# A change to a kernel

A Trainium2 kernel in Tile. Each change is traced through the code before it is run; then its result is given, and at the end why.

## The inputs

The reference program's inputs, by name, type and shape:

~~~text
x: float32 [2708, 128]
adj: float32 [2708, 2708]
L0_gnn_W: float32 [128, 128]
L0_gnn_b: float32 [128]
L1_gnn_W: float32 [128, 128]
L1_gnn_a: float32 [1, 256]
L2_gnn_weight: float32 [128, 128]
L2_gnn_bias: float32 [128]
L3_gnn_node_weight: float32 [256, 128]
L3_gnn_node_bias: float32 [128]
L3_gnn_edge_weight: float32 [128, 128]
L3_gnn_edge_bias: float32 [128]
~~~

## The kernel

This version passes the check below. Parts that the changes do not touch are left out, as marked.

~~~python
import itertools
import math
from contextlib import ExitStack, contextmanager, nullcontext
import concourse.bass as bass
import concourse.tile as tile
from concourse import mybir
from concourse.masks import make_identity
from concourse._compat import with_exitstack
F32 = mybir.dt.float32
F16 = mybir.dt.float16
BF16 = mybir.dt.bfloat16
F32R = mybir.dt.float32r
I32 = mybir.dt.int32
AF = mybir.ActivationFunctionType
ALU = mybir.AluOpType
AX = mybir.AxisListType
N = 2708
F = 128
P = 128
NT = (N + P - 1) // P
NP = NT * P
BW = 512
NB = (N + BW - 1) // BW
KH = NT // 2
HALF = N // 2
SAMPLES = (1, 2, 3)
NS = len(SAMPLES) * P
CAP = 126
FIRST = NS // P
GM = 26
SENTINEL = 1.0e29
EMPTY = -1.0e5
RC_MAX = 10.0
MAXNORM = 1.0 - 0.004
MIN_NORM = 1e-15
MIN_NORM2 = 1e-30
LN_EPS = 1e-5
ATANH_MAX = 0.5 * math.log((1.0 + MAXNORM) / (1.0 - MAXNORM))
def rows(t):
    return min(P, N - t * P)
def width(b):
    return min(BW, N - b * BW)
def tiles(b):
    return range(b * (BW // P), min(NT, (b + 1) * (BW // P)))
@with_exitstack
# ... lines 46 to 62 left out
):
    nc = tc.nc
    const = ctx.enter_context(tc.tile_pool(name="const", bufs=1))
    col = ctx.enter_context(tc.tile_pool(name="col", bufs=1))
    psum = ctx.enter_context(tc.tile_pool(name="psum", bufs=1, space=bass.MemoryType.PSUM))
    ident = const.tile([P, P], F32, tag="ident", name="ident")
    make_identity(nc, ident)
    ones = const.tile([P, P], F32, tag="ones", name="ones")
    nc.gpsimd.memset(ones, 1.0)
    mean_w = const.tile([P, P], F32, tag="mean_w", name="mean_w")
    nc.gpsimd.memset(mean_w, 1.0 / F)
    centre_w = const.tile([P, P], F32, tag="centre_w", name="centre_w")
    nc.gpsimd.tensor_sub(centre_w, ident, mean_w)
    mean_to = const.tile([P, 4, 4], F32, tag="mean_to", name="mean_to")
# ... lines 77 to 79 left out
    eps_c = const.tile([P, 1], F32, tag="eps", name="eps_c")
    nc.gpsimd.memset(eps_c, LN_EPS)
    one_c = const.tile([P, 1], F32, tag="one", name="one_c")
    nc.gpsimd.memset(one_c, 1.0)
    ones_b = const.tile([P, P], BF16, tag="ones_b", name="ones_b")
    nc.gpsimd.memset(ones_b, 1.0)
    upper = const.tile([P, P], BF16, tag="upper", name="upper")
# ... lines 87 to 90 left out
    iota_i = const.tile([P, P], I32, tag="iota_i", name="iota_i")
    def iota(name, n, base, step, channel, dt=F32):
        nc.gpsimd.iota(iota_i[:, :n], pattern=[[step, n]], base=base, channel_multiplier=channel)
        t = const.tile([P, n], dt, tag=name, name=name)
        nc.gpsimd.tensor_copy(t, iota_i[:, :n])
        return t
# ... lines 97 to 102 left out
    valid = const.tile([P, NT], F32, tag="valid", name="valid")
    nc.gpsimd.tensor_scalar(valid, node_z, 0.0, None, op0=ALU.is_lt)
    pad_big = const.tile([P, NT], F32, tag="pad_big", name="pad_big")
    nc.gpsimd.tensor_scalar(pad_big, node_z, 0.0, None, op0=ALU.is_ge)
    nc.gpsimd.tensor_scalar(pad_big, pad_big, 1.0e30, None, op0=ALU.mult)
    neg_sum = const.tile([P, NB * NB], F32, tag="neg_sum", name="neg_sum")
    nc.gpsimd.memset(neg_sum, 0.0)
    row_sum = const.tile([P, NT], F32, tag="row_sum", name="row_sum")
    x = const.tile([P, NP], F32, tag="x", name="x")
    nc.gpsimd.memset(x[:, N:], 0.0)
    def load_const(src, shape, name):
        t = const.tile(shape, F32, tag=name, name=name)
        nc.scalar.dma_start(out=t, in_=src)
        return t
# ... lines 117 to 119 left out
    w1ext = const.tile([P, F + 2], F32, tag="w1ext", name="w1ext")
# ... lines 121 to 123 left out
    w2T_s, b2_s, b3n_s, b3e_s = (const.tile([P, F], F32, tag=n, name=n) for n in ("w2T_s", "b2_s", "b3n_s", "b3e_s"))
    w3_s = const.tile([P, 3 * F], F32, tag="w3_s", name="w3_s")
    def load_later():
        nc.scalar.dma_start(out=w2T_s, in_=w2T)
        nc.scalar.dma_start(out=b2_s, in_=b2.partition_broadcast(P))
        nc.scalar.dma_start(out=w3_s[:, :F], in_=w3e)
        nc.scalar.dma_start(out=w3_s[:, F : 2 * F], in_=w3n[:F, :])
        nc.scalar.dma_start(out=w3_s[:, 2 * F :], in_=w3n[F:, :])
        nc.scalar.dma_start(out=b3n_s, in_=b3n.partition_broadcast(P))
        nc.scalar.dma_start(out=b3e_s, in_=b3e.partition_broadcast(P))
    def centre(w, n, name):
        m = const.tile([P, n], F32, tag=name, name=name)
        nc.vector.tensor_reduce(m, w, AX.X, ALU.add)
        nc.vector.tensor_scalar(m, m, 1.0 / F, None, op0=ALU.mult)
        nc.vector.tensor_tensor(w, w, m.unsqueeze(2).to_broadcast([P, n, F]), op=ALU.subtract)
    centre(w0T_s.unsqueeze(1), 1, "w0_m")
    def acc_tile(b, name):
        return psum.tile([P, BW], F32, tag=f"acc{b}", name=name)
    def ps_tile(name):
        return psum.tile([P, BW], F32, tag="ps", name=name, bufs=2)
    pools = {}
    PE, ACT, DVE = mybir.EngineType.PE, mybir.EngineType.Activation, mybir.EngineType.DVE
    latest = {}
    @contextmanager
    def queued(*engines):
        traced = nc.cur_bb.bb.instructions
        n = len(traced)
        with ExitStack() as st:
            for e in engines:
                if e in latest:
                    st.enter_context(tc.issue_after(latest[e]))
            yield
        for i in traced[n:]:
            if i.engine in engines:
                latest[i.engine] = i
    def big_tile(tag, name, node_major=True, bufs=1):
        shape = [P, NT, F] if node_major else [P, NP]
        return pools["big"].tile(shape, F32, tag=tag, name=name, bufs=bufs)
    def bslice(b):
        return slice(b * BW, b * BW + width(b))
    def stream_pool():
        return tc.tile_pool(name="stream", bufs=3)
    def a_row(pool, k):
        t = pool.tile([P, N], F32, tag="as", name=f"as{k}")
        nc.sync.dma_start(out=t[: rows(k), :], in_=adjT[k * P : k * P + rows(k), :])
        return t
    def column_sums(dst, sq, b, w_col):
        for t in tiles(b):
            o = t * P - b * BW
            nc.tensor.matmul(dst[:, t : t + 1], lhsT=sq[:, o : o + P], rhs=w_col, start=True, stop=True)
    def square_block(src, b, name):
        sq = pools["blk"].tile([P, BW], F32, tag="sq", name=name)
        w = width(b)
        if w % P:
            nc.gpsimd.memset(sq[:, w : len(tiles(b)) * P], 0.0)
        nc.scalar.activation(sq[:, :w], src, AF.Square)
        return sq
    def bcast_block(src, b, name):
        ps = ps_tile(name)
        for t in tiles(b):
            o = t * P - b * BW
            nc.tensor.transpose(ps[:, o : o + P], src[:, t : t + 1].to_broadcast([P, P]), ident)
        return ps
    def spread(ps, src, b):
        for i, t in enumerate(tiles(b)):
            nc.tensor.transpose(ps[:, i * P : (i + 1) * P], src[:, i : i + 1].to_broadcast([P, P]), ident)
        return ps
    def norm_wide(pv, s, b, out, sq, r):
        w = width(b)
        nc.scalar.activation(sq[:, :w], s, AF.Square)
        nc.tensor.matmul(pv[:, :w], lhsT=mean_w, rhs=sq[:, :w], start=True, stop=True)
        nc.scalar.activation(r[:, :w], pv[:, :w], AF.Sqrt, bias=eps_c)
        nc.vector.reciprocal(r[:, :w], r[:, :w])
        nc.vector.tensor_mul(out, s, r[:, :w])
    def node_major_products(rhs, n, evict):
        per = BW // n
# ... lines 200 to 211 left out
    def layernorm(s, emit=None):
        st = acc_tile(0, "ln_st")
# ... lines 214 to 220 left out
        rstd = col.tile([P, NT], F32, tag="rstd", name="rstd")
# ... lines 222 to 230 left out
    def c_tile(name, n=NT):
        return col.tile([P, n], F32, tag=name, name=name)
    def clipped_norm(name, src, n=NT):
        t = c_tile(name, n)
        nc.vector.tensor_scalar(t, src, MIN_NORM2, None, op0=ALU.max)
        nc.scalar.activation(t, t, AF.Sqrt)
        return t
    def proj_scale(name, norm, n=NT):
        t = c_tile(name, n)
        nc.vector.tensor_scalar(t, norm, MAXNORM, None, op0=ALU.max)
        nc.vector.reciprocal(t, t)
        nc.vector.tensor_scalar(t, t, MAXNORM, None, op0=ALU.mult)
        return t
# ... lines 244 to 263 left out
    def divided(name, a, b, n=NT):
        t = c_tile(name, n)
        nc.vector.reciprocal(t, b)
        nc.vector.tensor_mul(t, a, t)
        return t
    def multiplied(name, a, b, n=NT):
        t = c_tile(name, n)
        nc.vector.tensor_mul(t, a, b)
        return t
    y = const.tile([P, F], F32, tag="y", name="y")
    y2 = c_tile("y2", 1)
    bsum = const.tile([P, F], F32, tag="bsum", name="bsum")
    w2ext = const.tile([P, F + 1], F32, tag="w2ext", name="w2ext")
    def prepare_rest():
        ysq = const.tile([P, F], F32, tag="ysq", name="ysq")
        nc.vector.tensor_mul(ysq, b2_s, b2_s)
        nc.vector.tensor_reduce(y2, ysq, AX.X, ALU.add)
        bn = clipped_norm("bn", y2, 1)
        bt = c_tile("bt", 1)
        nc.scalar.activation(bt, bn, AF.Tanh)
        bs = multiplied("bs", divided("bq", bt, bn, 1), proj_scale("bp", bt, 1), 1)
        nc.vector.tensor_scalar(y, b2_s, bs, None, op0=ALU.mult)
        nc.vector.tensor_mul(ysq, y, y)
        nc.vector.tensor_reduce(y2, ysq, AX.X, ALU.add)
        nc.vector.tensor_copy(w2ext[:, :F], w2T_s)
        nc.vector.tensor_mul(ysq, w2T_s, y)
        nc.vector.tensor_reduce(w2ext[:, F:], ysq, AX.X, ALU.add)
        nc.vector.tensor_add(bsum, b3n_s, b3e_s)
        centre(w3_s.rearrange("p (n f) -> p n f", f=F), 3, "w3_m")
        centre(bsum.unsqueeze(1), 1, "bs_m")
    def dense_attention(u_sb, xw_d, rc, w_row, w_col):
        with tc.tile_pool(name="l1", bufs=2) as lp, tc.tile_pool(name="slices", bufs=NT) as slp:
            xw = big_tile("z1", "xw_again")
            nc.sync.dma_start(out=xw, in_=xw_d.rearrange("(t p) f -> p t f", p=P))
            steps = [(b, j) for b in range(NB) for j in range(NT)]
            den, den_t, rb = {}, {}, {}
            slices, uacc = {}, {}
            def leaky_exp(t):
                nc.vector.scalar_tensor_tensor(t, t, 0.01, t, op0=ALU.mult, op1=ALU.max)
                nc.scalar.activation(t, t, AF.Exp)
            def prepare(i):
                b, j = steps[i]
                w, jw = width(b), rows(j)
                if j == 0:
                    pr = ps_tile(f"rb{b}")
# ... lines 309 to 311 left out
                    rb[b] = lp.tile([P, BW], F32, tag="rb", name=f"rb{b}")
# ... lines 313 to 317 left out
                d = lp.tile([P, NT, P], F32, tag="den", name=f"den{i}")
# ... lines 319 to 322 left out
                dt = lp.tile([P, BW], F32, tag="den_t", name=f"den_t{i}")
# ... lines 324 to 326 left out
            def numerator(i):
# ... lines 328 to 331 left out
                for k in range(NT):
                    kw = rows(k)
                    if j == 0:
                        slices[k] = slp.tile([P, BW], F32, tag="sl", name=f"sl{b}_{k}")
# ... lines 336 to 339 left out
                att = lp.tile([P, BW], F32, tag="att", name=f"att{i}")
                inv = lp.tile([P, BW], F32, tag="inv", name=f"inv{i}")
# ... lines 342 to 349 left out
            def aggregate(i, att):
# ... lines 351 to 357 left out
                if j == NT - 1:
                    ut = lp.tile([P, BW], F32, tag="ut", name=f"ut{b}", bufs=1)
# ... lines 360 to 375 left out
    def general_rest(u_sb):
        with stream_pool() as sp, tc.tile_pool(name="l3", bufs=1) as l3:
# ... lines 378 to 400 left out
            tmp = big_tile("z2", "l2_tmp")
            def evict_mx(t0, m, ps):
                nc.vector.tensor_copy(mx[:, t0 : t0 + m, :], ps)
                nc.scalar.activation(tmp[:, t0 : t0 + m, :], ps, AF.Square)
# ... lines 405 to 458 left out
            su = ps_tile("su")
# ... lines 460 to 489 left out
            nd = [l3.tile([P, NT, 3, F], BF16, tag=f"nd{n}", name=f"nd{n}") for n in range(n_mask)]
            def evict_p(t0, m, ps):
                nc.vector.tensor_copy(edge[:, t0 : t0 + m, :], ps[:, :, :F])
                for n in range(n_mask):
                    rest = pools["blk"].tile([P, F], F32, tag="rest", name=f"rest{t0}_{n}", bufs=3)
                    for u in range(m):
                        part = ps[:, u, (n + 1) * F : (n + 2) * F]
                        dst = nd[n][:, t0 + u]
                        nc.scalar.copy(dst[:, 0, :], part)
                        nc.vector.tensor_sub(rest, part, dst[:, 0, :])
                        nc.scalar.copy(dst[:, 1, :], rest)
                        nc.vector.tensor_sub(dst[:, 2, :], rest, dst[:, 1, :])
            node_major_products(w3_s, 3 * F, evict_p)
            acc = [acc_tile(b, f"a3_{b}") for b in range(NB)]
            for k in range(NT):
# ... lines 505 to 507 left out
                for n in range(n_mask):
                    m = l3.tile([P, N], BF16, tag=f"mask{n}", name=f"mask{n}_{k}", bufs=1)
# ... lines 510 to 512 left out
                dg = pools["blk"].tile([P, P], F32, tag="dg", name=f"dg{k}")
# ... lines 514 to 544 left out
    e1_l, e2_l, gj_l, occ_l = (col.tile([P, GM], F32, tag=n, name=n) for n in ("e1_l", "e2_l", "gj_l", "occ_l"))
    inval = col.tile([P, GM], F32, tag="inval", name="inval")
    row_i = col.tile([P, 2, GM], I32, tag="row_i", name="row_i")
    xw_i = col.tile([P, GM], I32, tag="xw_i", name="xw_i")
    flag_i = col.tile([1, 1], I32, tag="flag_i", name="flag_i")
    sc = col.tile([P, GM], F32, tag="sc", name="sc")
    bi = col.tile([P, GM], F32, tag="bi", name="bi")
    def group_matrix(dst, g):
        pg = ps_tile(f"gb{g}")
        nc.tensor.transpose(pg[:, :P], gj_l[:, g : g + 1].to_broadcast([P, P]), ident)
        nc.scalar.activation(dst[:, g, 2:], pg[:, 2:P], AF.Relu, scale=sc[:, g : g + 1], bias=bi[:, g : g + 1])
    rc = col.tile([P, NT, 2], F32, tag="rc", name="rc")
    rcl = col.tile([P, 2, NT], F32, tag="rcl", name="rcl")
    cmp_v = col.tile([P, 2, NT], F32, tag="cmp_v", name="cmp_v")
    samples = col.tile([P, NS], F32, tag="samples", name="samples")
    w_first = samples.rearrange("p (g j) -> p g j", j=P)
    counts = col.tile([P, 2, NS], BF16, tag="counts", name="counts")
    nc.gpsimd.memset(counts, 0.0)
    counted = col.tile([P, 2, NT + 1], F32, tag="counted", name="counted")
    nc.gpsimd.memset(counted[:, :, 0:1], 0.0)
    xw = const.tile([P, NT, F], F32, tag="xw", name="xw")
    xw_d = tc.dram_tile([NP, F], F32, name="xw_d")
    w_col = w1ext[:, F : F + 1]
    w_row = w1ext[:, F + 1 : F + 2]
    def prepare_finish():
        pw = ps_tile("pw")
        nc.tensor.matmul(pw[:, :2], lhsT=w1T_s, rhs=a1_s, start=True, stop=True)
        nc.vector.tensor_copy(w1ext[:, F : F + 2], pw[:, :2])
        centre(w1ext[:, :F].unsqueeze(1), 1, "w1_m")
        pb0 = ps_tile("pb0")
        nc.tensor.matmul(pb0[:, :1], lhsT=centre_w, rhs=b0_s, start=True, stop=True)
        nc.vector.tensor_copy(b0_s, pb0[:, :1])
    late = ctx.enter_context(tc.tile_pool(name="late", bufs=1))
    q_b = late.tile([P, NP], F32, tag="q_b", name="q_b")
    ut = late.tile([P, NP], F32, tag="ut", name="ut")
    ctx_keep = ctx.enter_context(ExitStack())
    keep = ctx_keep.enter_context(tc.tile_pool(name="keep", bufs=1))
# ... lines 582 to 592 left out
    def fetch_next():
        while True:
            if not waiting:
                waiting.extend(itertools.islice(fetches, 1))
            if not waiting:
                return
            d, c = waiting[0]
            if c == NB - 1:
                t = thin_place((0, 1, 2, 0)[d], f"B{d}_{c}")
            elif free_places:
                held.setdefault(d, []).append(free_places.pop(0))
                t = big_place(held[d][-1], f"B{d}_{c}")
            else:
                return
            waiting.pop()
            kept[d, c] = fill_tile(t, d, c)
# ... lines 609 to 639 left out
    def fill_tile(t, d, c):
        w = width(c)
        k0 = d * BW
        full = width(d) // P
        nc.sync.dma_start(
            out=t[:, :full, :w],
            in_=adjT[k0 : k0 + full * P, bslice(c)].rearrange("(t p) c -> p t c", p=P),
        )
        if full < len(tiles(d)):
            nc.gpsimd.memset(t[:, full, :w], 0.0)
            nc.sync.dma_start(out=t[: N - k0 - full * P, full, :w], in_=adjT[k0 + full * P :, bslice(c)])
        return t
    def big_place(i, name):
        if i == 11:
            return ut[:, : 4 * BW].rearrange("p (t c) -> p t c", c=BW)
        return keep.tile([P, 4, BW], F32, tag=f"place{i}", name=name)
    def thin_place(i, name, nt=4):
        return keep.tile([P, nt, width(NB - 1)], F32, tag=f"thin{i}", name=name)
    with tc.tile_pool(name="tri", bufs=1) as tp:
# ... lines 659 to 662 left out
        acc = [acc_tile(b, f"a0_{b}") for b in range(NB)]
        begun = set()
        def load_tile(d, c):
            name = f"A{d}_{c}"
            if c == NB - 1 and d not in (2, 3):
                t = thin_place(min(d, d % 2 + 2), name, len(tiles(d)))
            elif d < c:
                t = tp.tile([P, 4, BW], F32, tag="up", name=name, bufs=3)
            elif d < NB - 1:
                t = big_place(places[d, c], name)
            else:
                t = keep.tile([P, 2, BW], F32, tag="last", name=name, bufs=NB - 1)
            return fill_tile(t, d, c)
# ... lines 676 to 730 left out
        def row_products(c):
            for e in range(c + 1):
                multiply(c, e, kept[c, e])
        def centred(blocks):
            for b in blocks:
                w, cs = width(b), bslice(b)
                xc = ps_tile(f"xc{b}")
                nc.tensor.matmul(xc[:, :w], lhsT=centre_w, rhs=x[:, cs], start=True, stop=True)
                nc.scalar.copy(x[:, cs], xc[:, :w])
        works = {}
        def cuts(c):
            return [(i, i * P, min(P, width(c) - i * P)) for i in range(len(tiles(c)))]
        def node_span(c):
            return slice(tiles(c)[0], tiles(c)[-1] + 1)
        def last_products(c, part):
            with queued(PE):
                if part == 0 and c >= NB - 2:
                    unit(c)
                todo = [(d, k) for d in range(NB - 2, NB) if d >= c for k in tiles(d)]
                for d, k in todo[2 * part : 2 * part + 2]:
                    multiply(d, c, kept[d, c], [k])
        def degree_rows(c):
            w = width(c)
            works[c] = tp.tile([P, 4, BW], F32, tag="up", name=f"work{c}", bufs=3)
            with queued(PE):
                pd = spread(ps_tile(f"db{c}"), dcol[:, node_span(c)], c)
            with queued(ACT):
                nc.scalar.copy(works[c][:, 0, :w], pd[:, :w])
        def summed_up(c):
            w, cs = width(c), bslice(c)
            dw, s, sq = (works[c][:, i, :w] for i in range(3))
            with queued(DVE):
                nc.vector.tensor_mul(s, acc[c][:, :w], dw)
                nc.vector.scalar_tensor_tensor(s, s, b0_s, x[:, cs], op0=ALU.add, op1=ALU.add)
            with queued(ACT):
                nc.scalar.activation(sq, s, AF.Square)
        def norm_roots(c):
# ... lines 768 to 780 left out
            r = col.tile([4, P], F32, tag="norm_r", name=f"norm_r{c}", bufs=2)
# ... lines 782 to 848 left out
        def count(c, a=0, b=8):
            with queued(DVE):
                for t, i in itertools.islice(itertools.product(tiles(c), range(2)), a, b):
                    nc.vector.scalar_tensor_tensor(
                        counts[:, i, :],
                        samples,
                        cmp_v[:, i, t : t + 1],
                        counts[:, i, :],
                        op0=ALU.is_gt,
                        op1=ALU.add,
                        accum_out=counted[:, i, t + 1 : t + 2],
                    )
# ... lines 861 to 863 left out
        def check(d, c, t):
            nt, w = len(tiles(d)), width(c)
            with tc.issue_after(rooted[0]) if rooted else nullcontext():
                checks[d, c] = nc.scalar.activation(
                    below[:, :nt, :w],
                    t[:, :nt, :w],
                    AF.Relu,
                    scale=-1.0,
                    accum_out=neg_sum[:, NB * c + d : NB * c + d + 1],
                ).ins
        rooted = []
        for c in range(NB):
# ... lines 876 to 896 left out
            for d in range(NB - 2, NB):
                check(d, c, at[d])
            if c < 2:
                centred(range(3 * c, 3 * c + 3))
# ... lines 901 to 908 left out
        fetch_next()
# ... lines 910 to 946 left out
    with ctx_keep:
# ... lines 948 to 954 left out
        with tc.tile_pool(name="sort", bufs=1) as st_p:
            def srt(shape, name, dt=F32, bufs=1, tag=None):
                return st_p.tile(shape, dt, tag=tag or name, name=name, bufs=bufs)
# ... lines 958 to 1154 left out
    def grouped_attention(u_sb):
        adj_h = adjT.rearrange("k (h w) -> (k h) w", h=2)
        chunks = [(0, BW), (BW, 2 * BW), (2 * BW, HALF)]
        with tc.tile_pool(name="main", bufs=1) as mp:
            w_all = mp.tile([P, GM, P], F32, tag="w_all", name="w_all")
            xw_g = mp.tile([P, GM, F], F32, tag="xw_g", name="xw_g")
            nc.vector.tensor_copy(w_all[:, FIRST:, 0], sc[:, FIRST:])
            nc.vector.tensor_copy(w_all[:, FIRST:, 1], bi[:, FIRST:])
            def group_xw(g):
                nc.gpsimd.indirect_dma_start(
                    out=xw_g[:, g, :],
                    out_offset=None,
                    in_=xw_d,
                    in_offset=bass.IndirectOffsetOnAxis(ap=xw_i[:, g : g + 1], axis=0),
                )
            def node_major_u(t):
                pu = ps_tile(f"pu{t}")
                kw = rows(t)
                nc.tensor.transpose(pu[:, :P], ut[:, t * P : (t + 1) * P], ident)
                nc.vector.tensor_scalar(u_sb[:kw, t, :], pu[:kw, :P], e2[:kw, t : t + 1], None, op0=ALU.mult)
            nc.gpsimd.memset(ut[:, N:], 0.0)
            for h in range(2):
# ... lines 1177 to 1180 left out
                def gather(g):
                    gat[g] = mp.tile([P, HALF], F32, tag="gat", name=f"gat{h}_{g}", bufs=4)
                    return nc.gpsimd.indirect_dma_start(
                        out=gat[g],
                        out_offset=None,
                        in_=adj_h,
                        in_offset=bass.IndirectOffsetOnAxis(ap=row_i[:, h, g : g + 1], axis=0),
                    )
                def aggregate(g, att):
                    for c, (ca, cb) in enumerate(chunks):
                        nc.tensor.matmul(
                            uacc[c][:, : cb - ca],
                            lhsT=xw_g[:, g, :],
                            rhs=att[:, ca:cb],
                            start=(g == 0),
                            stop=(g == GM - 1),
                        )
# ... lines 1198 to 1204 left out
                for g in range(GM):
# ... lines 1206 to 1215 left out
                    ln_n = mp.tile([P, HALF], F32, tag="ln_n", name=f"ln{h}_{g}", bufs=2)
                    att = mp.tile([P, HALF], F32, tag="att", name=f"att{h}_{g}", bufs=3)
# ... lines 1218 to 1221 left out
                    for c, (ca, cb) in enumerate(chunks):
                        tag, nb = num_tags[(3 * g + c) % 5]
                        num = psum.tile([P, BW], F32, tag=tag, name=f"num{h}_{g}_{c}", bufs=nb)
# ... lines 1225 to 1246 left out
    def fast_rest(u_sb, pieces, scratch_pool, blk):
        rot = {"n": 0}
        def scratch(name):
            tag, nb = (("acc3", 1), ("ps", 2), ("acc4", 1), ("ps", 2), ("acc5", 1))[rot["n"] % 5]
            rot["n"] += 1
            return psum.tile([P, BW], F32, tag=tag, name=name, bufs=nb)
        def small(name, n):
            return scratch_pool.tile([P, n], F32, tag=name, name=name)
        def tile_span(b):
            return tiles(b)[0], tiles(b)[-1] + 1
        def product(weights, b, name):
            w = width(b)
            acc = psum.tile([P, BW], F32, tag=f"acc{b % 3}", name=name)
            for i in range(2):
                pc = pieces(b, i)
                for t in range(KH):
                    k = i * KH + t
                    kw = rows(k)
                    nc.tensor.matmul(
                        acc[:, :w],
                        lhsT=weights[:kw, k, :],
                        rhs=pc[:kw, t, :w],
                        start=(k == 0),
                        stop=(k == NT - 1),
                    )
            return acc
        def feature_sums(sq, b, name, w_col):
            st = scratch(name)
            column_sums_at(st, sq, b, w_col)
            return st
        def column_sums_at(st, sq, b, w_col, at=0):
            for i, t in enumerate(tiles(b)):
                nc.tensor.matmul(
                    st[:, at + i : at + i + 1], lhsT=sq[:, i * P : (i + 1) * P], rhs=w_col, start=True, stop=True
                )
        def atanh(name, z, n):
            lg = small(name + "l", n)
            nc.vector.tensor_scalar(lg, z, -1.0, 1.0, op0=ALU.mult, op1=ALU.add)
            nc.vector.reciprocal(lg, lg)
            nc.vector.scalar_tensor_tensor(lg, z, 1.0, lg, op0=ALU.add, op1=ALU.mult)
            nc.scalar.activation(lg, lg, AF.Ln)
            w = small(name + "w", n)
            nc.vector.tensor_mul(w, z, z)
            ser = small(name + "s", n)
            nc.vector.tensor_scalar(ser, w, 1.0 / 19.0, None, op0=ALU.mult)
            for d in (17, 15, 13, 11, 9, 7, 5, 3):
                nc.vector.scalar_tensor_tensor(ser, ser, 1.0 / d, w, op0=ALU.add, op1=ALU.mult)
            nc.vector.scalar_tensor_tensor(ser, ser, 1.0, z, op0=ALU.add, op1=ALU.mult)
            nc.vector.scalar_tensor_tensor(ser, z, 0.3, ser, op0=ALU.is_lt, op1=ALU.mult)
            nc.vector.tensor_scalar(w, z, 0.3, 0.5, op0=ALU.is_ge, op1=ALU.mult)
            nc.vector.tensor_mul(lg, lg, w)
            nc.vector.tensor_add(ser, ser, lg)
            return ser
        sums = scratch_pool.tile([P, 3, NT], F32, tag="sums", name="sums")
        var, mx2, mxy = sums[:, 0, :], sums[:, 1, :], sums[:, 2, :]
        rstd = scratch_pool.tile([P, NT], F32, tag="rstd", name="rstd1")
        mx = q_b.rearrange("p (t f) -> p t f", f=F)
        h = mx
        def after_attention(b, acc):
            w, cs = width(b), bslice(b)
            ta, tb = tile_span(b)
            n = tb - ta
            s = blk.tile([P, BW], F32, tag="s", name=f"s1_{b}")
            nc.vector.tensor_add(s[:, :w], acc[:, :w], x[:, cs])
            st = feature_sums(square_block(s[:, :w], b, f"asq{b}"), b, f"st1_{b}", mean_w[:, 0:1])
            nc.vector.tensor_copy(var[:, ta:tb], st[:, :n])
            nc.scalar.activation(rstd[:, ta:tb], st[:, :n], AF.Sqrt, bias=eps_c)
            nc.vector.reciprocal(rstd[:, ta:tb], rstd[:, ta:tb])
            pr = spread(scratch(f"pr{b}"), rstd[:, ta:tb], b)
            nc.vector.tensor_mul(x[:, cs], s[:, :w], pr[:, :w])
            for t0 in range(ta, tb, 2):
                pm = scratch(f"mx{t0}")
                for i in range(2):
                    nc.tensor.matmul(
                        pm[:, i * (F + 1) : (i + 1) * (F + 1)],
                        lhsT=x[:, (t0 + i) * P : (t0 + i + 1) * P],
                        rhs=w2ext,
                        start=True,
                        stop=True,
                    )
                pv = pm[:, : 2 * (F + 1)].rearrange("p (t f) -> p t f", f=F + 1)
                nc.scalar.copy(mx[:, t0 : t0 + 2, :], pv[:, :, :F])
                nc.vector.tensor_copy(mxy[:, t0 : t0 + 2], pv[:, :, F])
            for i, t in enumerate(tiles(b)):
                junk = blk.tile([P, F], F32, tag="junk", name=f"junk{t}")
                nc.scalar.activation(junk, mx[:, t, :], AF.Square, accum_out=mx2[:, t : t + 1])
        def hyperbolic(q, ta, tb):
            n = tb - ta
            def T(name):
                return small(f"{name}_{q}", n)
            def stt(o, i0, sc, i1, op0, op1):
                nc.vector.scalar_tensor_tensor(o, i0, sc, i1, op0=op0, op1=op1)
            v, m2, my, r = var[:, ta:tb], mx2[:, ta:tb], mxy[:, ta:tb], rstd[:, ta:tb]
            nr = scratch_pool.tile([P, 2, n], F32, tag=f"nr_{q}", name=f"nr_{q}")
# ... lines 1341 to 1346 left out
            inv = scratch_pool.tile([P, 2, n], F32, tag=f"inv_{q}", name=f"inv_{q}")
# ... lines 1348 to 1391 left out
            for i, t in enumerate(range(ta, tb)):
                yt = blk.tile([P, F], F32, tag="yt", name=f"yt{t}")
# ... lines 1394 to 1396 left out
        for b in range(NB):
            after_attention(b, product(u_sb, b, f"a1_{b}"))
            if b in spans:
                hyperbolic(b, *spans[b])
        edge = ut.rearrange("p (t f) -> p t f", f=F)
        node = scratch_pool.tile([P, NT, 2, F], F32R, tag="node", name="node")
        def after_hyperbolic(b, acc):
            w, cs = width(b), bslice(b)
            ta, tb = tile_span(b)
            n = tb - ta
            s = blk.tile([P, BW], F32, tag="s", name=f"s2_{b}")
            su = scratch(f"su{b}")
            column_sums_at(su, square_block(acc[:, :w], b, f"usq{b}"), b, ones[:, 0:1])
            nc.vector.tensor_scalar(s[:, :w], acc[:, :w], 0.0, None, op0=ALU.max)
            column_sums_at(su, square_block(s[:, :w], b, f"rsq{b}"), b, ones[:, 0:1], at=n)
            nr = small("unr", 8)
            inv = small("uinv", 8)
            nc.vector.tensor_scalar(nr[:, : 2 * n], su[:, : 2 * n], MIN_NORM2, None, op0=ALU.max)
            nc.scalar.activation(nr[:, : 2 * n], nr[:, : 2 * n], AF.Sqrt)
            nc.vector.reciprocal(inv[:, : 2 * n], nr[:, : 2 * n])
            g = small("g", 4)
            nc.vector.tensor_scalar(g[:, :n], inv[:, :n], ATANH_MAX, 1.0, op0=ALU.mult, op1=ALU.min)
            nc.vector.tensor_mul(g[:, :n], g[:, :n], nr[:, n : 2 * n])
            nc.scalar.activation(g[:, :n], g[:, :n], AF.Tanh)
            nc.vector.scalar_tensor_tensor(
                g[:, :n], g[:, :n], MAXNORM, inv[:, n : 2 * n], op0=ALU.min, op1=ALU.mult
            )
            pg = spread(scratch(f"pg{b}"), g, b)
            nc.vector.tensor_mul(s[:, :w], s[:, :w], pg[:, :w])
            nc.vector.tensor_add(s[:, :w], s[:, :w], x[:, cs])
            pm = scratch(f"mean{b}")
            nc.tensor.matmul(pm[:, :w], lhsT=mean_w, rhs=s[:, :w], start=True, stop=True)
            nc.vector.tensor_sub(s[:, :w], s[:, :w], pm[:, :w])
            norm_wide(scratch(f"var2_{b}"), s[:, :w], b, x[:, cs], blk.tile([P, BW], F32, tag="sq", name=f"wsq2_{b}"), blk.tile([P, BW], F32, tag="rs", name=f"rs2_{b}"))
            for t0 in range(ta, tb, 2):
                pp = scratch(f"pp{t0}")
                for i in range(2):
                    nc.tensor.matmul(
                        pp[:, i * 2 * F : (i + 1) * 2 * F],
                        lhsT=x[:, (t0 + i) * P : (t0 + i + 1) * P],
                        rhs=w3_s[:, : 2 * F],
                        start=True,
                        stop=True,
                    )
                pv = pp.rearrange("p (t n f) -> p t n f", t=2, f=F)
                nc.scalar.copy(edge[:, t0 : t0 + 2, :], pv[:, :, 0, :])
                dst = node[:, t0 : t0 + 2]
                nc.scalar.copy(dst[:, :, 0, :], pv[:, :, 1, :])
                nc.vector.tensor_sub(dst[:, :, 1, :], pv[:, :, 1, :], dst[:, :, 0, :].bitcast(F32))
        for b in range(NB):
            after_hyperbolic(b, product(h, b, f"a2_{b}"))
        for b in range(NB):
            w, cs = width(b), bslice(b)
            acc = psum.tile([P, BW], F32, tag=f"acc{b % 3}", name=f"a3_{b}")
            for i in range(2):
                pc = pieces(b, i)
                for ma, mb in ((0, 6), (6, KH)):
                    mask = scratch_pool.tile([P, 6, BW], F32R, tag="mask", name=f"mask{b}_{i}_{ma}", bufs=2)
                    last = i == 1 and mb == KH
                    mf = mb - 1 if last else mb
                    nc.vector.tensor_scalar(
                        mask[:, : mf - ma, :w], pc[:, ma:mf, :w], 0.0, None, op0=ALU.is_gt
                    )
                    if last:
                        kw = rows(NT - 1)
                        nc.vector.tensor_scalar(
                            mask[:kw, mf - ma, :w], pc[:kw, mf, :w], 0.0, None, op0=ALU.is_gt
                        )
                    for t in range(ma, mb):
                        k = i * KH + t
                        kw = rows(k)
                        nc.tensor.matmul(
                            acc[:, :w],
                            lhsT=edge[:kw, k, :],
                            rhs=pc[:kw, t, :w],
                            start=(k == 0),
                            stop=False,
                            skip_group_check=True,
                        )
                        for j in range(2):
                            nc.tensor.matmul(
                                acc[:, :w],
                                lhsT=node[:kw, k, j, :],
                                rhs=mask[:kw, t - ma, :w],
                                start=False,
                                stop=(k == NT - 1 and j == 1),
                                skip_group_check=True,
                            )
                        if k in tiles(b):
                            o = k * P - b * BW
                            dg = blk.tile([P, P], F32, tag="dg", name=f"dg{k}")
                            nc.vector.tensor_mul(dg[:kw, :kw], pc[:kw, t, o : o + kw], ident[:kw, :kw])
                            nc.tensor.matmul(
                                acc[:, o : o + kw],
                                lhsT=bsum[:kw, :],
                                rhs=dg[:kw, :kw],
                                start=False,
                                stop=False,
                                skip_group_check=True,
                            )
            s = blk.tile([P, BW], F32, tag="s", name=f"s3_{b}")
            nc.vector.scalar_tensor_tensor(s[:, :w], x[:, cs], 2.0, acc[:, :w], op0=ALU.mult, op1=ALU.add)
            ob = blk.tile([P, BW], F32, tag="ob", name=f"ob{b}")
            norm_wide(scratch(f"var3_{b}"), s[:, :w], b, ob[:, :w], blk.tile([P, BW], F32, tag="sq", name=f"wsq3_{b}"), blk.tile([P, BW], F32, tag="rs", name=f"rs3_{b}"))
            nc.sync.dma_start(out=outT[:, cs], in_=ob[:, :w])
    flag = nc.values_load(flag_i, min_val=0, max_val=1)
    with tc.If(flag > 0) as cmp:
        with tc.tile_pool(name="any", bufs=1) as any_p, tc.tile_pool(name="blk", bufs=2) as blk:
            pools["big"] = any_p
            pools["blk"] = blk
            u_sb = big_tile("z2", "u_any")
            dense_attention(u_sb, xw_d, rc, w_row, w_col)
            general_rest(u_sb)
    with cmp.Else():
        nc.scalar.preload_act_table_set("natural_log_exp_and_others")
        with tc.tile_pool(name="cb_a", bufs=2) as cb_a:
            u_sb = xw
            grouped_attention(u_sb)
            with (
                tc.tile_pool(name="cb_b", bufs=1) as cb_b,
                tc.tile_pool(name="rest", bufs=1) as rest_p,
                tc.tile_pool(name="blk2", bufs=2) as blk2,
            ):
                pools["blk"] = blk2
                count = {"n": 0}
                def pieces(b, i):
                    n = count["n"]
                    count["n"] += 1
                    pool = cb_b if n % 3 == 2 else cb_a
                    t = pool.tile([P, KH, BW], F32, tag="cb", name=f"cb{n}")
                    w, cs = width(b), bslice(b)
                    full = KH - i
                    k0 = i * KH * P
                    if n < 3:
                        with tc.issue_after(marks["begun"]):
                            nc.gpsimd.memset(t[:, :, 0:1], 0.0)
                    nc.sync.dma_start(
                        out=t[:, :full, :w],
                        in_=adjT[k0 : k0 + full * P, cs].rearrange("(t p) c -> p t c", p=P),
                    )
                    if i:
                        nc.sync.dma_start(out=t[: rows(NT - 1), full, :w], in_=adjT[k0 + full * P :, cs])
                    return t
                fast_rest(u_sb, pieces, rest_p, blk2)
def kernel(**inputs):
    import numpy as _np
    import concourse.bacc as _bacc
    import concourse.tile as _tile
    from concourse import mybir as _mybir
    from concourse.bass_utils import run_bass_kernel_spmd as _run
    a = {name: _np.asarray(v) for name, v in inputs.items()}
    laid = {
        "xT": a["x"].T,
        "adjT": a["adj"].T,
        "w0T": a["L0_gnn_W"].T,
        "b0": a["L0_gnn_b"].reshape(F, 1),
        "w1": a["L1_gnn_W"],
        "w1T": a["L1_gnn_W"].T,
        "a1": a["L1_gnn_a"].reshape(2, F).T,
        "w2T": a["L2_gnn_weight"].T,
        "b2": a["L2_gnn_bias"],
        "w3n": a["L3_gnn_node_weight"],
        "b3n": a["L3_gnn_node_bias"],
        "w3e": a["L3_gnn_edge_weight"],
        "b3e": a["L3_gnn_edge_bias"],
    }
    nc = _bacc.Bacc("TRN2", target_bir_lowering=False, num_devices=1)
    arrays, args = {}, []
    for name, v in laid.items():
        v = _np.ascontiguousarray(v)
        arrays[f"in_{name}_dram"] = v
        args.append(nc.dram_tensor(f"in_{name}_dram", v.shape, _mybir.dt.from_np(v.dtype), kind="ExternalInput").ap())
    args.append(nc.dram_tensor("out_0_dram", (F, N), _mybir.dt.float32, kind="ExternalOutput").ap())
    with _tile.TileContext(nc) as tc:
        kernel_body(tc, *args)
    r = _run(nc, [arrays], core_ids=[0])
    return _np.ascontiguousarray(r.results[0]["out_0_dram"].T)
~~~

## The check

Each version is built for the chip and then run in the instruction-level simulator with its race detector on. The run must end, and the outputs must be finite and agree with the reference within bounds. A version can fail by a data race, a semaphore race, a deadlock, NaN or inf, wrong values, a read of memory that it has not written, or a refusal by the build. The simulator fills memory that was never written with NaN and refuses most reads of bytes that still belong to an earlier tile. Tile gives a tile its slot at its first write; tiles of one tag take their slots in the order in which the code first writes them, while other ready work may be reordered; a deadlock over slots is found when the kernel is built.

## Change 1, to the kernel above

~~~diff
--- before.py
+++ after.py
@@ -105,6 +105,14 @@
     pad_big = const.tile([P, NT], F32, tag="pad_big", name="pad_big")
     nc.gpsimd.tensor_scalar(pad_big, node_z, 0.0, None, op0=ALU.is_ge)
     nc.gpsimd.tensor_scalar(pad_big, pad_big, 1.0e30, None, op0=ALU.mult)
+    sel = const.tile([P, 4], F32R, tag="sel", name="sel")
+    sel_f = const.tile([P, 4], F32, tag="sel_f", name="sel_f")
+    nc.gpsimd.memset(sel_f, 0.0)
+    for i in range(4):
+        nc.gpsimd.memset(sel_f[32 * i : 32 * i + 2, i : i + 1], 1.0)
+    nc.gpsimd.tensor_copy(sel, sel_f)
+    odd = const.tile([P, 1], F32, tag="odd", name="odd")
+    sign = const.tile([P, 1], F32, tag="sign", name="sign")
     neg_sum = const.tile([P, NB * NB], F32, tag="neg_sum", name="neg_sum")
     nc.gpsimd.memset(neg_sum, 0.0)
     row_sum = const.tile([P, NT], F32, tag="row_sum", name="row_sum")
@@ -289,6 +297,8 @@
         nc.vector.tensor_mul(ysq, w2T_s, y)
         nc.vector.tensor_reduce(w2ext[:, F:], ysq, AX.X, ALU.add)
         nc.vector.tensor_add(bsum, b3n_s, b3e_s)
+        nc.vector.tensor_reduce(odd, ident.rearrange("p (a b) -> p b a", b=2)[:, 1, :], AX.X, ALU.add)
+        nc.vector.tensor_scalar(sign, odd, -2.0, 1.0, op0=ALU.mult, op1=ALU.add)
         centre(w3_s.rearrange("p (n f) -> p n f", f=F), 3, "w3_m")
         centre(bsum.unsqueeze(1), 1, "bs_m")
     def dense_attention(u_sb, xw_d, rc, w_row, w_col):
@@ -564,6 +574,7 @@
     nc.gpsimd.memset(counted[:, :, 0:1], 0.0)
     xw = const.tile([P, NT, F], F32, tag="xw", name="xw")
     xw_d = tc.dram_tile([NP, F], F32, name="xw_d")
+    diag_d = tc.dram_tile([N, 1], F32, name="diag_d")
     w_col = w1ext[:, F : F + 1]
     w_row = w1ext[:, F + 1 : F + 2]
     def prepare_finish():
@@ -906,6 +917,7 @@
                 prepare_finish()
         with tc.issue_after(scaled), tc.issue_after(rooted[0]):
             prepare_rest()
+        nc.sync.dma_start(out=diag_d, in_=bass.AP(tensor=adjT.tensor, offset=0, ap=[[N + 1, N], [1, 1]]))
         fetch_next()
         degree_rows(0)
         degree_rows(1)
@@ -1279,6 +1291,43 @@
                 nc.tensor.matmul(
                     st[:, at + i : at + i + 1], lhsT=sq[:, i * P : (i + 1) * P], rhs=w_col, start=True, stop=True
                 )
+        def group_sums(st, at, sq, b, w_cols):
+            for i in range(len(tiles(b))):
+                nc.tensor.matmul(
+                    st[32 * i : 32 * i + 32, at : at + P],
+                    lhsT=w_cols[:, :32],
+                    rhs=sq[:, i * P : (i + 1) * P],
+                    start=True,
+                    stop=True,
+                )
+        def group_spread(name, r, b):
+            n = len(tiles(b))
+            two = blk.tile([P, P], F32R, tag="two", name=f"two_{name}", bufs=3)
+            nc.scalar.activation(two[: 32 * n, :], r, AF.Copy, scale=sign[: 32 * n, :])
+            nc.vector.scalar_tensor_tensor(
+                two[: 32 * n, :], r, odd[: 32 * n, :], two[: 32 * n, :].bitcast(F32), op0=ALU.mult, op1=ALU.add
+            )
+            ps = scratch(name)
+            for i in range(n):
+                nc.tensor.matmul(
+                    ps[:, i * P : (i + 1) * P],
+                    lhsT=sel[: 32 * n, i : i + 1].to_broadcast([32 * n, P]),
+                    rhs=two[: 32 * n, :],
+                    start=True,
+                    stop=True,
+                )
+            return ps
+        def group_roots(name, st, b):
+            n = 32 * len(tiles(b))
+            r = blk.tile([P, P], F32, tag="gr", name=name)
+            nc.scalar.activation(r[:n, :], st[:n, :P], AF.Sqrt, bias=eps_c[:n, :])
+            nc.vector.reciprocal(r[:n, :], r[:n, :])
+            return r[:n, :]
+        def norm_groups(q, s, b, out):
+            st = scratch(f"st_{q}{b}")
+            group_sums(st, 0, square_block(s, b, f"sq_{q}{b}"), b, mean_w)
+            pr = group_spread(f"pr_{q}{b}", group_roots(f"gr_{q}{b}", st, b), b)
+            nc.vector.tensor_mul(out, s, pr[:, : width(b)])
         def atanh(name, z, n):
             lg = small(name + "l", n)
             nc.vector.tensor_scalar(lg, z, -1.0, 1.0, op0=ALU.mult, op1=ALU.add)
@@ -1308,11 +1357,22 @@
             n = tb - ta
             s = blk.tile([P, BW], F32, tag="s", name=f"s1_{b}")
             nc.vector.tensor_add(s[:, :w], acc[:, :w], x[:, cs])
-            st = feature_sums(square_block(s[:, :w], b, f"asq{b}"), b, f"st1_{b}", mean_w[:, 0:1])
+            asq = square_block(s[:, :w], b, f"asq{b}")
+            if b == NB - 1:
+                st = feature_sums(asq, b, f"st1_{b}", mean_w[:, 0:1])
+            else:
+                sg = scratch(f"sg{b}")
+                group_sums(sg, 0, asq, b, mean_w)
+                v4 = blk.tile([P, P], F32, tag="v4", name=f"v4_{b}")
+                nc.vector.tensor_copy(v4, sg[:, :P])
+                pr = group_spread(f"pr{b}", group_roots(f"gr{b}", sg, b), b)
+                st = scratch(f"st1_{b}")
+                nc.tensor.matmul(st[:, :4], lhsT=v4, rhs=ident[:, ::32], start=True, stop=True)
             nc.vector.tensor_copy(var[:, ta:tb], st[:, :n])
             nc.scalar.activation(rstd[:, ta:tb], st[:, :n], AF.Sqrt, bias=eps_c)
             nc.vector.reciprocal(rstd[:, ta:tb], rstd[:, ta:tb])
-            pr = spread(scratch(f"pr{b}"), rstd[:, ta:tb], b)
+            if b == NB - 1:
+                pr = spread(scratch(f"pr{b}"), rstd[:, ta:tb], b)
             nc.vector.tensor_mul(x[:, cs], s[:, :w], pr[:, :w])
             for t0 in range(ta, tb, 2):
                 pm = scratch(f"mx{t0}")
@@ -1405,29 +1465,29 @@
             ta, tb = tile_span(b)
             n = tb - ta
             s = blk.tile([P, BW], F32, tag="s", name=f"s2_{b}")
+            if w % P:
+                nc.gpsimd.memset(s[:, w : n * P], 0.0)
             su = scratch(f"su{b}")
-            column_sums_at(su, square_block(acc[:, :w], b, f"usq{b}"), b, ones[:, 0:1])
+            group_sums(su, 0, square_block(acc[:, :w], b, f"usq{b}"), b, ones)
             nc.vector.tensor_scalar(s[:, :w], acc[:, :w], 0.0, None, op0=ALU.max)
-            column_sums_at(su, square_block(s[:, :w], b, f"rsq{b}"), b, ones[:, 0:1], at=n)
-            nr = small("unr", 8)
-            inv = small("uinv", 8)
-            nc.vector.tensor_scalar(nr[:, : 2 * n], su[:, : 2 * n], MIN_NORM2, None, op0=ALU.max)
-            nc.scalar.activation(nr[:, : 2 * n], nr[:, : 2 * n], AF.Sqrt)
-            nc.vector.reciprocal(inv[:, : 2 * n], nr[:, : 2 * n])
-            g = small("g", 4)
-            nc.vector.tensor_scalar(g[:, :n], inv[:, :n], ATANH_MAX, 1.0, op0=ALU.mult, op1=ALU.min)
-            nc.vector.tensor_mul(g[:, :n], g[:, :n], nr[:, n : 2 * n])
-            nc.scalar.activation(g[:, :n], g[:, :n], AF.Tanh)
-            nc.vector.scalar_tensor_tensor(
-                g[:, :n], g[:, :n], MAXNORM, inv[:, n : 2 * n], op0=ALU.min, op1=ALU.mult
-            )
-            pg = spread(scratch(f"pg{b}"), g, b)
+            group_sums(su, 2 * P, s, b, mean_w)
+            group_sums(su, P, square_block(s[:, :w], b, f"rsq{b}"), b, ones)
+            pm = group_spread(f"mean{b}", su[: 32 * n, 2 * P : 3 * P], b)
+            nr = blk.tile([P, 2 * P], F32, tag="unr", name=f"unr{b}", bufs=1)[: 32 * n]
+            inv = blk.tile([P, 2 * P], F32, tag="uinv", name=f"uinv{b}", bufs=1)[: 32 * n]
+            g = blk.tile([P, P], F32, tag="ug", name=f"ug{b}", bufs=1)[: 32 * n]
+            nc.vector.tensor_scalar(nr, su[: 32 * n, : 2 * P], MIN_NORM2, None, op0=ALU.max)
+            nc.scalar.activation(nr, nr, AF.Sqrt)
+            nc.vector.reciprocal(inv, nr)
+            nc.vector.tensor_scalar(g, inv[:, :P], ATANH_MAX, 1.0, op0=ALU.mult, op1=ALU.min)
+            nc.vector.tensor_mul(g, g, nr[:, P:])
+            nc.scalar.activation(g, g, AF.Tanh)
+            nc.vector.scalar_tensor_tensor(g, g, MAXNORM, inv[:, P:], op0=ALU.min, op1=ALU.mult)
+            nc.vector.tensor_sub(s[:, :w], s[:, :w], pm[:, :w])
+            pg = group_spread(f"pg{b}", g, b)
             nc.vector.tensor_mul(s[:, :w], s[:, :w], pg[:, :w])
             nc.vector.tensor_add(s[:, :w], s[:, :w], x[:, cs])
-            pm = scratch(f"mean{b}")
-            nc.tensor.matmul(pm[:, :w], lhsT=mean_w, rhs=s[:, :w], start=True, stop=True)
-            nc.vector.tensor_sub(s[:, :w], s[:, :w], pm[:, :w])
-            norm_wide(scratch(f"var2_{b}"), s[:, :w], b, x[:, cs], blk.tile([P, BW], F32, tag="sq", name=f"wsq2_{b}"), blk.tile([P, BW], F32, tag="rs", name=f"rs2_{b}"))
+            norm_groups("l2_", s[:, :w], b, x[:, cs])
             for t0 in range(ta, tb, 2):
                 pp = scratch(f"pp{t0}")
                 for i in range(2):
@@ -1445,11 +1505,13 @@
                 nc.vector.tensor_sub(dst[:, :, 1, :], pv[:, :, 1, :], dst[:, :, 0, :].bitcast(F32))
         for b in range(NB):
             after_hyperbolic(b, product(h, b, f"a2_{b}"))
+        kw = rows(NT - 1)
+        nc.gpsimd.dma_start(out=edge[kw : kw + 1, NT - 1, :], in_=bsum[0:1, :])
         for b in range(NB):
             w, cs = width(b), bslice(b)
             acc = psum.tile([P, BW], F32, tag=f"acc{b % 3}", name=f"a3_{b}")
             for i in range(2):
-                pc = pieces(b, i)
+                pc = pieces(b, i, i == 1)
                 for ma, mb in ((0, 6), (6, KH)):
                     mask = scratch_pool.tile([P, 6, BW], F32R, tag="mask", name=f"mask{b}_{i}_{ma}", bufs=2)
                     last = i == 1 and mb == KH
@@ -1465,10 +1527,11 @@
                     for t in range(ma, mb):
                         k = i * KH + t
                         kw = rows(k)
+                        ke = kw + (k == NT - 1)
                         nc.tensor.matmul(
                             acc[:, :w],
-                            lhsT=edge[:kw, k, :],
-                            rhs=pc[:kw, t, :w],
+                            lhsT=edge[:ke, k, :],
+                            rhs=pc[:ke, t, :w],
                             start=(k == 0),
                             stop=False,
                             skip_group_check=True,
@@ -1482,22 +1545,13 @@
                                 stop=(k == NT - 1 and j == 1),
                                 skip_group_check=True,
                             )
-                        if k in tiles(b):
-                            o = k * P - b * BW
-                            dg = blk.tile([P, P], F32, tag="dg", name=f"dg{k}")
-                            nc.vector.tensor_mul(dg[:kw, :kw], pc[:kw, t, o : o + kw], ident[:kw, :kw])
-                            nc.tensor.matmul(
-                                acc[:, o : o + kw],
-                                lhsT=bsum[:kw, :],
-                                rhs=dg[:kw, :kw],
-                                start=False,
-                                stop=False,
-                                skip_group_check=True,
-                            )
             s = blk.tile([P, BW], F32, tag="s", name=f"s3_{b}")
             nc.vector.scalar_tensor_tensor(s[:, :w], x[:, cs], 2.0, acc[:, :w], op0=ALU.mult, op1=ALU.add)
             ob = blk.tile([P, BW], F32, tag="ob", name=f"ob{b}")
-            norm_wide(scratch(f"var3_{b}"), s[:, :w], b, ob[:, :w], blk.tile([P, BW], F32, tag="sq", name=f"wsq3_{b}"), blk.tile([P, BW], F32, tag="rs", name=f"rs3_{b}"))
+            if b == NB - 1:
+                norm_wide(scratch(f"var3_{b}"), s[:, :w], b, ob[:, :w], blk.tile([P, BW], F32, tag="sq", name=f"wsq3_{b}"), blk.tile([P, BW], F32, tag="rs", name=f"rs3_{b}"))
+            else:
+                norm_groups("l3_", s[:, :w], b, ob[:, :w])
             nc.sync.dma_start(out=outT[:, cs], in_=ob[:, :w])
     flag = nc.values_load(flag_i, min_val=0, max_val=1)
     with tc.If(flag > 0) as cmp:
@@ -1519,7 +1573,7 @@
             ):
                 pools["blk"] = blk2
                 count = {"n": 0}
-                def pieces(b, i):
+                def pieces(b, i, diagonal=False):
                     n = count["n"]
                     count["n"] += 1
                     pool = cb_b if n % 3 == 2 else cb_a
@@ -1535,7 +1589,12 @@
                         in_=adjT[k0 : k0 + full * P, cs].rearrange("(t p) c -> p t c", p=P),
                     )
                     if i:
-                        nc.sync.dma_start(out=t[: rows(NT - 1), full, :w], in_=adjT[k0 + full * P :, cs])
+                        kw = rows(NT - 1)
+                        nc.sync.dma_start(out=t[:kw, full, :w], in_=adjT[k0 + full * P :, cs])
+                        if diagonal:
+                            nc.sync.dma_start(
+                                out=t[kw : kw + 1, full, :w], in_=diag_d[cs, :].rearrange("c o -> o c")
+                            )
                     return t
                 fast_rest(u_sb, pieces, rest_p, blk2)
 def kernel(**inputs):
~~~

### Trace

1. The hunks, in order.
- H1: const tiles `sel` (F32R), `sel_f`, `odd`, `sign`; GpSimd memsets and a copy.
- H2: `prepare_rest` writes `odd` and `sign`.
- H3, H4: DRAM tile `diag_d` [2708, 1], filled from `adjT` with step N+1.
- H5: helpers `group_sums`, `group_spread`, `group_roots`, `norm_groups`; tags `two` (3 slots) and `gr`; PSUM through `scratch`.
- H6: `after_attention` for b<5 uses `sg`, `v4`, `pr`, `st`.
- H7: `after_hyperbolic` uses three column ranges of `su`, tags `unr`, `uinv`, `ug`; the mean is subtracted earlier.
- H8 to H12: the `dg` matmul goes; row 20 of `edge[:, 21]` and of `pc[:, 10]` carry `bsum` and the diagonal; `norm_groups` for b<5.

2. Constants. N=2708, NT=22, NB=6, KH=11, `rows(21)`=20, `width(5)`=148, and `tiles(5)` is 20, 21. `sel_f` is zeroed whole, then column i gets 1.0 on partitions 32i and 32i+1, starting at 0, 32, 64, 96. `odd` sums `ident[p, 2a+1]`, which is 1 for odd p. `sign = odd*-2 + 1` is +1 for even p and -1 for odd p. Are they written before the first read? `prepare_rest()` is called in the `tri` section, ahead of the `If`, and the readers sit in `fast_rest`. The lines around that call are left out; the call itself is printed.

3. `group_sums`. For each i, `st[32i:32i+32, at:at+128]` = `w_cols[:, :32].T @ sq[:, 128i:128i+128]`. K=128, M=32, N=128, all fp32. Every one of the 32 rows holds the same per-node sum. Is an output at partition 96 legal? The Trainium skill, "TensorE: Matmul & The Clock Gate", allows column tiles at 0/32/64/96, taken from the output's start partition, and says different output slices `32j:32j+32` run as column groups. The same page quotes an xbus table that marks quadrant 3 unsupported, yet it reports a measured 4×4 packing. The rule for tile positions admits i=3. All four matmuls share one row tile, so no row-tile bank collision arises.

4. Three writes in `su`, at columns 0, 256 and 128, each with `start=True, stop=True`. Does a later start spoil earlier data? The Trainium skill, "PSUM — Partial Sum Buffer", states that it clears the written-bits of the bank and quadrant, not the data. Nothing accumulates here, so columns 0:384 keep their values. For b=5 only partitions 0:64 are written, and the readers take `su[: 32 * n, ...]` with n=2.

5. `group_spread`. ScalarE writes `two = round(sign*r)`. VectorE then writes `r*odd + two`. Even rows keep hi=round(r); odd rows become r − round(r). `sel[:, i]` broadcast to [32n, 128] adds rows 32i and 32i+1, giving hi+lo = r for tile i on all 128 partitions. The other rows are multiplied by 0, so they must be finite; all 32n rows are written from finite r. Both writers have an F32R output, and both matmul operands are F32R. For `mean{b}`, r lies in PSUM: one PSUM tensor input, with `odd` and `two` in SBUF from partition 0, which is legal. The in-place write covers exactly the same elements as `in1`. ScalarE and VectorE both read `su`; Tile orders two engines in one bank of a tile.

6. Padding at b=5. `group_sums(su, 2 * P, s, b, mean_w)` reads `s[:, 0:256]`, and only 0:148 is written by the `max`. The line `nc.gpsimd.memset(s[:, w : n * P], 0.0)` fills 148:256. `square_block` does the same for `sq`. On the pad, `nr`=1e-15, `inv`=1e15, g = tanh(1e-15)*1e15, all finite; `group_roots` gives 1/sqrt(1e-5). No NaN comes from there.

7. `after_attention`, b=0..4. `sg[:, :P]` is written on all 128 partitions. `st[node, j]` = sum over p of `v4[p, node]*ident[p, 32j]` = `v4[32j, node]`, the variance of tile j, in the layout `feature_sums` gave. `var` and `rstd` are filled as before. For b=5 the old path runs unchanged.

8. The moved mean. Old: relu·g + x − mean(relu·g + x). New: (relu − mean(relu))·g + x. g is one value per node, so they differ by mean(x). `after_attention` takes mean(s²) as the variance with no subtraction, so its `s` and the `x` it writes are already centred per node. The two forms agree up to rounding. `rsq` is traced before `tensor_sub(s, s, pm)`, so the norm uses the uncentred relu, and Tile orders that write after the reads.

9. PSUM slots. `scratch` cycles acc3, ps, acc4, ps, acc5: five slots. `after_attention(0)`: sg acc3, pr ps, st acc4, pm ps, pm acc5. b=1 repeats with the same phase; the second `ps` slot serves `pm` while `pr` is live. After b=5 (st, pr, pm) the count is 28. `after_hyperbolic(0)`: su ps, pm acc5, pg acc3, st ps, pr acc4, pp ps, pp acc5. The first `pp` needs the slot of `su`, whose last reader is the `nr` line, long done. A slot returns only after four other calls for acc tags, and after one other `ps` call; no tile here lives across more than two later calls. So two `ps` slots suffice. `unr`, `uinv`, `ug` with one slot are released inside their block, and `two` is consumed at once. No cycle forms.

10. The diagonal. The last address is 2707·2709 = 2708² − 1, in bounds. The Trainium skill, "DMA: Bandwidth & Descriptors", says k divides the slowest dim, here 4 engines with 677 one-element descriptors each, far under 65,535. The last dim is `[1, 1]`. `diag_d` is a Tile DRAM tile, written once and read later, so the read waits on the write.

11. The extra row. `edge[20, 21, :]` is first written by the copy in `after_hyperbolic(5)`, then by the GpSimd DMA from `bsum[0:1]`, same dtype, ordered by Tile. In `pieces` with i=1, `full`=10, rows 0:20 come from `adjT` and row 20 from `diag_d[cs]`. At k=21, t=10, `ke`=21: the added term is `bsum[f]*adjT[c, c]` for each column c, which equals the removed `dg` products. The mask for that tile still reads `pc[:kw]`, and `node[:kw]` is unchanged. Of the removed block's waits, the edge matmul keeps those on `pc` and `acc`; `bsum` now reaches it through the GpSimd DMA into `edge`. Earlier `product` calls use `diagonal=False` and read `:kw`.

12. Space. `blk2` gains 1536+1024+1024+1024+1024+512 bytes and loses 1024 for `dg`, about 5 KiB a partition. The printed large tiles sum to about 180 KiB against about 208; part of `const` and `col` is left out, so no exact total is formed.

13. Weighing. No race, unwritten read, slot cycle or wrong value follows from the printed lines. The remaining risk is legality at build: the matmul output at partition 96, the zero-step F32R `lhsT`, and the one-element DMA. The riskiest new access is `st[96:128, ...]`, admitted by the tile-position rule; the riskiest read is `s[:, 148:256]`, closed by the new `memset`. The forecast is a pass, with a build refusal as the next most likely result.

Verdict before the run: it passes the check (chance of passing: 50 in 100).

### Result

The version passed the check.

## Why change 1 passed

A near version failed with a data race:

~~~text
PsumBankConflict: PSUM bank conflict (core 0): PE WRITE(pr0_14285) and the earlier PE WRITE(pr0_14285) both use PSUM bank 1, partitions 0-31, and nothing orders them: the earlier instruction is PE instruction #1168 and engine PE is only synchronized with PE instructions through #1163. PSUM collision: two Tensor Engine matmuls from different row tiles (stationary operands at SBUF partitions 0 and 32, tiling mode 32x128) write the same PSUM bank quadrant (partitions 0-127 and 0-127) without ordering. The PE array runs different row tiles of one tiling mode concurrently; on trn2 this is NRT error 1004 (PSUM_COLLISION) at 4 or more fp32 columns per matmul and silently wrong sums at 1-2 columns.
[cut]
~~~

From that version to this one:

~~~diff
--- before.py
+++ after.py
@@ -106,9 +106,9 @@
     nc.gpsimd.tensor_scalar(pad_big, node_z, 0.0, None, op0=ALU.is_ge)
     nc.gpsimd.tensor_scalar(pad_big, pad_big, 1.0e30, None, op0=ALU.mult)
-    sel = const.tile([P, P], F32R, tag="sel", name="sel")
-    sel_f = const.tile([P, P], F32, tag="sel_f", name="sel_f")
+    sel = const.tile([P, 4], F32R, tag="sel", name="sel")
+    sel_f = const.tile([P, 4], F32, tag="sel_f", name="sel_f")
     nc.gpsimd.memset(sel_f, 0.0)
     for i in range(4):
-        nc.gpsimd.memset(sel_f[32 * i : 32 * i + 2, :], 1.0)
+        nc.gpsimd.memset(sel_f[32 * i : 32 * i + 2, i : i + 1], 1.0)
     nc.gpsimd.tensor_copy(sel, sel_f)
     odd = const.tile([P, 1], F32, tag="odd", name="odd")
@@ -1312,6 +1312,6 @@
                 nc.tensor.matmul(
                     ps[:, i * P : (i + 1) * P],
-                    lhsT=sel[32 * i : 32 * i + 32, :],
-                    rhs=two[32 * i : 32 * i + 32, :],
+                    lhsT=sel[: 32 * n, i : i + 1].to_broadcast([32 * n, P]),
+                    rhs=two[: 32 * n, :],
                     start=True,
                     stop=True,
~~~

The place most open to failure is the matmul loop in `group_spread`. Its n matmuls write `ps[:, i * P : (i + 1) * P]`, which means partitions 0-127 of one PSUM bank, 128 fp32 columns each.

In the near version each matmul took `lhsT=sel[32 * i : 32 * i + 32, :]` and `rhs=two[32 * i : 32 * i + 32, :]`, so each ran in its own row tile. The message names this: tile `pr0`, "stationary operands at SBUF partitions 0 and 32, tiling mode 32x128", which matches i=0 and i=1.

The rule comes from the message and from the Trainium skill, "PSUM — Partial Sum Buffer": different row tiles of one tiling mode may not write one bank quadrant at once without synchronization, and on trn2 error 1004 is raised from 4 fp32 columns upward, with silently wrong sums at 1-2. The two agree.

The passing version uses `lhsT=sel[: 32 * n, i : i + 1].to_broadcast([32 * n, P])` and `rhs=two[: 32 * n, :]`. Every matmul starts at partition 0 with K=128 for b<5 and K=64 for b=5, so all of them share one row tile. The choice of group moves into the data: column i of `sel` is 1.0 only on rows 32i and 32i+1. The other rows meet a zero weight, and all 32n rows of `two` are written and finite. The chip was not run.

The trace in hindsight. Two of its statements are false, and neither bears on the result. Step 9 says the second `ps` slot serves `pm` while `pr` is live, but the first matmul into `pm` reads `x`, which is written by `nc.vector.tensor_mul(x[:, cs], s[:, :w], pr[:, :w])`, the only reader of `pr`, so `pr` is finished by then. Step 11 calls the copy in `after_hyperbolic(5)` the first write of `edge[20, 21, :]`, but `edge` is a view of `ut`, and `nc.gpsimd.memset(ut[:, N:], 0.0)` in `grouped_attention` already wrote columns 20:128 of that row. The row-tile question was put only to `group_sums` in step 3; step 5 checked the values and operands of `group_spread` but never asked whether its matmuls into one bank share a row tile, which is the deciding point. The result settles, for the build and simulator, the doubts of step 13: the output at partition 96, the zero-step F32R `lhsT` and the one-element DMA are accepted. It also settles step 12, where no space total could be formed. Step 8 inferred that `x` is centred from the use of mean(s²). The starting phase of `scratch` in step 9 matches the printed lines.

To carry over. When a change puts several matmuls into column ranges of one PSUM tile, check the start partition and row count of `lhsT` and `rhs` for each. Operands starting at 0, 32, 64 and 96 are different row tiles and, in one tiling mode and with nothing ordering them, collide when they write the same bank quadrant, while a common start with a zero/one selector keeps them in one row tile.
